# A change to a kernel

A Trainium2 kernel in raw Bass. Each change is traced through the code before it is run; then its result is given, and at the end why.

## The inputs

From the reference program:

~~~python
kernel_name = 'mk_seq_preln_d1_jaxref_r4_07a966'
~~~

The reference program's inputs, by name, type and shape:

~~~text
L0_attn_x: float32 [4, 512, 512]
L0_attn_Wq: float32 [512, 512]
L0_attn_bq: float32 [512]
L0_attn_Bq: float32 [16, 512]
L0_attn_Aq: float32 [512, 16]
L0_attn_Wk: float32 [512, 512]
L0_attn_bk: float32 [512]
L0_attn_Bk: float32 [16, 512]
L0_attn_Ak: float32 [512, 16]
L0_attn_Wv: float32 [512, 512]
L0_attn_bv: float32 [512]
L0_attn_Bv: float32 [16, 512]
L0_attn_Av: float32 [512, 16]
L0_attn_Wo: float32 [512, 512]
L0_attn_bo: float32 [512]
L0_attn_Bo: float32 [16, 512]
L0_attn_Ao: float32 [512, 16]
L0_ffn_w_gate: float32 [512, 2048]
L0_ffn_w_up: float32 [512, 2048]
L0_ffn_w_down: float32 [2048, 512]
~~~

## The kernel

This version passes the check below. Parts that the changes do not touch are left out, as marked.

~~~python
from contextlib import ExitStack
import concourse.bass as bass
import concourse.mybir as mybir
P = 128
F32 = mybir.dt.float32
F32R = mybir.dt.float32r
BF16 = mybir.dt.bfloat16
ALU = mybir.AluOpType
ACT = mybir.ActivationFunctionType
AX = mybir.AxisListType
BATCHES, L, D = 4, 512, 512
HEADS, HD, RANK = 16, 32, 16
FF = 2048
KT = D // P
TT = L // P
KK = L // P
GH = P // HD
GROUPS = HEADS // GH
NT = BATCHES * TT
J = 4
SB = FF // (J * P)
LORA = 8.0 / RANK
SCALE = HD ** -0.5
EPS = 1e-5
STACK = 3 * HD
UNITS = KK * GH
LAST = BATCHES - 1
PJ_LN, PJ_V, PJ_O = TT, TT, TT
AT_LN = 0
AT_Q0 = AT_LN + PJ_LN
AT_V = AT_Q0 + 2
AT_Q1 = AT_V + PJ_V
AT_Q = (AT_Q0, AT_Q1, AT_Q1 + 2)
PJ_START = AT_Q1 + 4
PJ_BODY = 2 * GROUPS + PJ_LN + PJ_V + PJ_O
STACK_DMAS = 16 * 3 * GH
M_AFTER = [0, 0] + [1] * 12 + [2, 2]
LN_AFTER = {1: 1, 8: 2, 10: 3}
def pj_use(what, slot=0):
    if what in ("q", "k"):
        return (0, 6, 8, 10)[slot] + (what == "k")
    return {"ln": 2, "v": 12, "o": 16}[what]
def block_kernel(nc, x, wqkvo, lora_b, lora_a, bias_cols, bo_rows, w_gu, w_down, out):
    x2_dram = nc.dram_tensor("x2_dram", [NT, P, D], F32, kind="Internal").ap()
# ... lines 45 to 49 left out
    with ExitStack() as ctx:
        def sb(name, at_kb, shape, dt=F32):
            return nc.alloc_sbuf_tensor_at(name, [P] + shape, dt, offset=start + int(at_kb * 1024))
        def sem(name):
            return ctx.enter_context(nc.semaphore(name))
        w_hi = [sb(f"w_hi_{n}", 16 * i, [KT, D], F32R) for i, n in enumerate("qkvo")]
        w_lo = [sb(f"w_lo_{n}", 16 * i + 8, [KT, D], F32R) for i, n in enumerate("qkvo")]
        w_raw = [sb(f"w_raw_{n}", 16 * i + 8, [KT, D]) for i, n in enumerate("qkvo")]
# ... lines 58 to 60 left out
        Q_HI, Q_LO, K_LO, K_HI = range(4)
        qk_parts1 = sb("qk_parts1", 128, [4, L], F32R)
        x_in = sb("x_in", 88, [2, D])
        x_res = sb("x_res", 92, [2, D])
        probs = sb("probs", 96, [2, GH, L])
        oT_hi = sb("oT_hi", 96, [GROUPS, L], F32R)
        oT_lo = sb("oT_lo", 104, [GROUPS, L], F32R)
        x_all = sb("x_all", 96, [3 * TT, D])
        p_sum = sb("p_sum", 112, [GH, L])
        v_sb = sb("v_sb", 120, [KK, D])
        o_raw = sb("o_raw", 128, [GROUPS, L])
        recip = sb("recip", 136, [L])
        bo_sb = sb("bo_sb", 138, [D])
        stacks = [sb(f"stack{g}", 140 + 16 * g, [2, GH, L], F32R) for g in range(GROUPS)]
        lora_stack = sb("lora_stack", 172, [2, 4, D], F32R)
        lora_raw = sb("lora_raw", 188, [2, 4, D])
        ident = sb("ident", 204, [P])
        row_max = sb("row_max", 204.5, [P], F32R)
        stats = sb("stats", 205, [4, 6])
        mv = sb("mv", 205.25, [NT, 2])
        rstd = sb("rstd", 205.5, [NT])
        neg_half = sb("neg_half", 205.75, [NT])
        var_eps = sb("var_eps", 206, [NT])
        neg_max = sb("neg_max", 206.25, [2, UNITS])
        bias = sb("bias", 206.5, [3, KT])
        ones = sb("ones", 206.75, [HD])
        gu_hi = sb("gu_hi", 0, [J, 2, KT * P], F32R)
        gu_lo = sb("gu_lo", 16, [J, 2, KT * P], F32R)
        gu_raw = sb("gu_raw", 16, [J, 2, KT * P])
# ... lines 90 to 108 left out
        xn2T_lo = sb("xn2T_lo", 172, [KT, NT * P], F32R)
        banks = [ctx.enter_context(nc.psum_tensor(f"bank{i}", [P, 512], F32)) for i in range(8)]
        ps_s, ps_m, ps_pj, ps_o, ps_sum = banks[0:2], banks[2:4], banks[4:6], banks[6], banks[7]
        ps_lora = [banks[i] for i in (0, 1, 6, 7, 2, 3)]
        ps_gate, ps_up, ps_y = banks[0:2], banks[2:4], banks[4:8]
        w_loaded = [sem(f"w_loaded_{n}") for n in "qkvo"]
        x_loaded = [sem(f"x_loaded{b}") for b in range(BATCHES)]
        lora_loaded, bias_loaded, bo_loaded = sem("lora_loaded"), sem("bias_loaded"), sem("bo_loaded")
        consts_ready, ident_zeroed = sem("consts_ready"), sem("ident_zeroed")
        lora_ready, lora_done = sem("lora_ready"), sem("lora_done")
        lora_zeroed, lora_hi, lora_lo = sem("lora_zeroed"), sem("lora_hi"), sem("lora_lo")
        stats_step, var_ready, rstd_ready = sem("stats_step"), sem("var_ready"), sem("rstd_ready")
        w_hi_done, w_lo_done = [[sem(f"w_{part}_done_{n}") for n in "qkvo"] for part in ("hi", "lo")]
        x_in_loaded = [sem(f"x_in_loaded{i}") for i in range(2)]
        xn_ready = sem("xn_ready")
        pj_ready, pj_done = sem("pj_ready"), sem("pj_done")
        xnT_hi_done, qk_hi_done = sem("xnT_hi_done"), sem("qk_hi_done")
# ... lines 126 to 139 left out
        x2_back = [sem(f"x2_back{c}") for c in range(BATCHES)]
        stats2_step, var2_ready, rstd2_ready = sem("stats2_step"), sem("var2_ready"), sem("rstd2_ready")
# ... lines 142 to 148 left out
        out_stored = sem("out_stored")
        def per_batch(body, eng, loop):
            body(0, True, False)
            with loop(1, LAST) as b:
                body(b, False, False)
            body(LAST, False, True)
        def per_block(step, loop):
            step(0, True, False)
            with loop(1, SB - 1) as s:
                step(s, False, False)
            step(SB - 1, False, True)
        def split_lora_lo(eng, ops, half):
            for side, copy in enumerate((2, 1)):
                eng.wait_ge(lora_hi, 2 * half + side + 1)
                if half and side:
                    eng.wait_ge(lora_lo, 3)
                rows, ms = slice(copy * HD, (copy + 1) * HD), slice(2 * half, 2 * half + 2)
                ops.tensor_tensor(lora_stack[rows, side, ms], lora_raw[rows, side, ms],
                                  lora_stack[rows, side, ms].bitcast(F32), ALU.subtract).then_inc(lora_lo, 1)
        def next_group(slot, b):
            return (slot + 1, b) if slot < GROUPS - 1 else (0, b + 1)
        def pj(b, what, slot=0, t=0):
            n = pj_use(what, slot)
            if isinstance(b, int) and b == LAST and what == "o":
                n = 2
            return PJ_START + PJ_BODY * b + n + t, (n + t) % 2
        block = ctx.enter_context(nc.Block())
        @block.sync
        def _(sp):
            sp.dma_start(x_all[:, 0:TT, :], x[:, 0:TT, :]).then_inc(x_loaded[0], 16)
            sp.wait_ge(lora_zeroed, 1)
            for copy in range(3):
                for side, factor in enumerate((lora_b, lora_a)):
                    sp.dma_start(lora_raw[copy * HD:copy * HD + RANK, side], factor).then_inc(lora_loaded, 16)
            for m in range(3):
                sp.dma_start(w_raw[m][:], wqkvo[m]).then_inc(w_loaded[m], 16)
                if m == 0:
                    sp.dma_start(bias[:], bias_cols).then_inc(bias_loaded, 16)
            for b in range(1, BATCHES - 1):
                sp.dma_start(x_all[:, b * TT:(b + 1) * TT, :], x[:, b * TT:(b + 1) * TT, :]).then_inc(x_loaded[b], 16)
            sp.dma_start(w_raw[3][:], wqkvo[3]).then_inc(w_loaded[3], 16)
            sp.wait_ge(xn_ready, TT)
            sp.dma_start(x_all[:, 0:TT, :], x[:, LAST * TT:, :]).then_inc(x_loaded[LAST], 16)
            sp.dma_start(bo_sb[:], bo_rows).then_inc(bo_loaded, 16)
            def held(value):
                return value if isinstance(value, int) else sp.snap(value)
            def stack(g, split, parts=qk_parts):
                sp.wait_ge(pj_done, split)
                for j in range(GH):
                    for row, (of_q, of_k) in enumerate(((Q_HI, K_HI), (Q_HI, K_LO), (Q_LO, K_HI))):
                        sp.dma_start(stacks[g][row * HD:(row + 1) * HD, :, j, :].bitcast(F32),
                                     parts[j * HD:(j + 1) * HD, of_q:of_k + 1:of_k - of_q, :].bitcast(F32))\
                          .then_inc(stack_loaded[g], 16)
            def load_x_in(b, t, transposed):
                at = held(((b + 1) * TT + t) * D)
                sp.wait_ge(pj_ready, transposed)
                sp.dma_start(x_in[:, t % 2, :], x_rows[:, bass.ds(at, D)]).then_inc(x_in_loaded[t % 2], 16)
            for g in range(3):
                if g == 2:
# ... lines 208 to 210 left out
            def body(b, first, last):
                for slot in range(GROUPS):
                    if not last and slot == 0:
                        for t in range(2 if first else 0, TT):
                            load_x_in(b, t, held(pj(b, "ln", 0, t - 2)[0] + 1) if t >= 2 else
                                      held(pj(b - 1, "ln", 0, t + 2)[0] + 1))
                    if slot == 0 or not last:
                        stack((slot + 3) % GROUPS, held(pj(b, "k", slot)[0] + 1))
                    if last and slot == 1:
                        sp.wait_ge(pj_ready, pj(b, "k", 0)[0] + 1)
                        for j in range(J):
                            sp.dma_start(gu_raw[:, j], w_gu[:, 0, j]).then_inc(gu_loaded[j], 16)
                        sp.dma_start(dn_raw[:], w_down[:, 0]).then_inc(dn_loaded, 16)
                        sp.wait_ge(stack_loaded[3], STACK_DMAS * BATCHES)
                        for c in range(BATCHES - 1):
                            if c == BATCHES - 2:
                                for i in range(2):
                                    sp.wait_ge(x2_stored[i], 16 * 2 * (BATCHES - 1))
                            sp.dma_start(y[:, c * TT:(c + 1) * TT, :],
                                         x2_dram[c * TT:(c + 1) * TT].rearrange("t p d -> p t d")).then_inc(x2_back[c], 16)
                for t in range(TT):
                    if t < 2:
                        at, stored = held((b * TT + t) * D), held(32 * b)
                        if not first:
                            sp.wait_ge(x2_stored[t], stored)
                        sp.dma_start(x_res[:, t, :], x_rows[:, bass.ds(at, D)]).then_inc(x_res_loaded[t], 16)
                for t in range(TT):
                    computed, at = held(pj(b, "o", 0, t)[0] + 1), held((b * TT + t) * P * D)
                    sp.wait_ge(pj_done, computed)
                    sp.dma_start(x2_flat[bass.ds(at, P * D)].rearrange("(p d) -> p d", p=P),
                                 x_res[:, t % 2, :]).then_inc(x2_stored[t % 2], 16)
                    if t < 2:
                        at, stored = held((b * TT + t + 2) * D), held(32 * b + 16)
                        sp.wait_ge(x2_stored[t], stored)
                        sp.dma_start(x_res[:, t, :], x_rows[:, bass.ds(at, D)]).then_inc(x_res_loaded[t], 16)
# ... lines 246 to 249 left out
            def block_step(s, first, last):
                if not first:
                    done, at = held(16 * s), held(s * J * D)
                    sp.wait_ge(down_ready, done)
                    sp.dma_start(dn_raw[:].rearrange("p j d -> p (j d)"), w_down_rows[:, bass.ds(at, J * D)]).then_inc(dn_loaded, 16)
                if not last:
                    for j in range(J):
                        done, at = held(16 * s + 12 + j + 1), held(((s + 1) * J + j) * 2 * KT * P)
                        sp.wait_ge(up_ready, done)
                        sp.dma_start(gu_raw[:, j].rearrange("p a n -> p (a n)"), w_gu_rows[:, bass.ds(at, 2 * KT * P)]).then_inc(gu_loaded[j], 16)
# ... lines 260 to 265 left out
        def _(pe):
            def three(dst, a_hi, a_lo, b_hi, b_lo, first, last):
                nc.tensor.matmul(dst, a_hi, b_hi, start=first, stop=False)
                nc.tensor.matmul(dst, a_hi, b_lo, start=False, stop=False)
                return nc.tensor.matmul(dst, a_lo, b_hi, start=False, stop=last)
            def pj_free(use):
                if not isinstance(use, int) or use >= 2:
                    pe.wait_ge(pj_done, use - 1)
            def project_q(m, g, use, bank, tiles=range(KT)):
                if 0 in tiles:
                    pj_free(use)
                for c in tiles:
                    last = three(ps_pj[bank][:], w_hi[m][:, c, g * P:(g + 1) * P], w_lo[m][:, c, g * P:(g + 1) * P],
                                 xnT_hi[:, c, :], xnT_lo[:, c, :], c == 0, c == KT - 1)
                if KT - 1 in tiles:
                    last.then_inc(pj_ready, 1)
            def project_v(t, use, bank):
                pj_free(use)
                for c in range(KT):
                    last = three(ps_pj[bank][:], xnT_hi[:, c, t * P:(t + 1) * P], xnT_lo[:, c, t * P:(t + 1) * P],
                                 w_hi[2][:, c, :], w_lo[2][:, c, :], c == 0, c == KT - 1)
                last.then_inc(pj_ready, 1)
            def transpose_x(t, use, bank):
                pj_free(use)
                for c in range(KT):
                    last = nc.tensor.transpose(ps_pj[bank][:, c * P:(c + 1) * P], x_in[:, t % 2, c * P:(c + 1) * P], ident[:])
                last.then_inc(pj_ready, 1)
            def maxima_tile(g, u, n):
                j, t = u // TT, u % TT
                if not isinstance(n, int) or n >= 2:
                    pe.wait_ge(m_done, n - 1)
                nc.tensor.matmul(ps_m[u % 2][:], stacks[g][0:STACK, 0, j, t * P:(t + 1) * P], stacks[g][0:STACK, 1, j, :],
                                 start=True, stop=True).then_inc(m_ready, 1)
            def transpose_max(group):
                pe.wait_ge(m_done, UNITS * (group + 1))
                if not isinstance(group, int) or group >= 2:
                    pe.wait_ge(recip_done, group - 1)
                nc.tensor.transpose(ps_sum[0:UNITS, 0:P], neg_max_of(group), ident[:]).then_inc(maxT_ready, 1)
            def neg_max_of(group):
                return neg_max[:, GPAR[0], :]
            GPAR = [0]
            def lora(uses):
                for n in uses:
                    m, c = n // KT, n % KT
                    if n >= len(ps_lora):
                        pe.wait_ge(lora_done, n - len(ps_lora) + 1)
                    pe.wait_ge(lora_lo, 2 * (m // 2 + 1))
                    nc.tensor.matmul(ps_lora[n % len(ps_lora)][:], lora_stack[0:STACK, 0, m, c * P:(c + 1) * P],
                                     lora_stack[0:STACK, 1, m, :],
                                     start=True, stop=True).then_inc(lora_ready, 1)
            lora(range(0, 6))
            pe.wait_ge(consts_ready, 3)
            for t in range(TT):
                pe.wait_ge(xn_ready, t + 1)
                transpose_x(t, AT_LN + t, (AT_LN + t) % 2)
            lora(range(6, 10))
# ... lines 322 to 421 left out
            def transpose_xn2(c):
                for t in range(TT):
                    if c == 0 and t == 0:
                        pe.wait_ge(pj_done, pj(LAST, "o", 0, TT - 1)[0] + 1)
                    if c >= 3:
                        pe.wait_ge(y_done, TT * (c - 3) + t + 1)
                    pe.wait_ge(xn2_ready, TT * c + t + 1)
                    for k in range(KT):
                        mm = nc.tensor.transpose(ps_y[t][:, k * P:(k + 1) * P], xn2[:, t, k * P:(k + 1) * P], ident[:])
                    mm.then_inc(xn2T_ready, 1)
            def down(q, s, c):
                if c == 0:
                    pe.wait_ge(ffw_lo, 5 * s + 5)
                pe.wait_ge(hT_lo_done, q + 1)
                pe.wait_ge(hT_hi_done, q + 1)
                for t in range(TT):
                    if not isinstance(q, int) or q >= 1:
                        pe.wait_ge(y_done, TT * (q - 1) + t + 1)
                    for j in range(J):
                        mm = three(ps_y[t][:], hT_hi[:, j, t * P:(t + 1) * P], hT_lo[:, j, t * P:(t + 1) * P],
                                   dn_hi[:, j, :], dn_lo[:, j, :], j == 0, j == J - 1)
                    mm.then_inc(down_ready, 1)
            transpose_xn2(0)
            def block_step(s, first, last):
                for c in range(BATCHES):
# ... lines 447 to 463 left out
                    if first and c >= 1:
                        pe.wait_ge(xn2T_done, min(TT * (c + 2), NT))
                    if c:
                        down(q - 1, s, c - 1)
                    elif not first:
                        down(q - 1, s - 1, BATCHES - 1)
            per_block(block_step, pe.Fori)
            down(NT - 1, SB - 1, BATCHES - 1)
        @block.gpsimd
        def _(pool):
            nc.gpsimd.memset(ident[:], 0.0).then_inc(ident_zeroed, 1)
            nc.gpsimd.memset(neg_half[:], -0.5).then_inc(consts_ready, 1)
            nc.gpsimd.memset(ones[:], 1.0).then_inc(consts_ready, 1)
            pool.wait_ge(ident_zeroed, 1)
            nc.gpsimd.affine_select(out=ident[:], in_=ident[:], compare_op=ALU.not_equal, fill=1.0, base=0,
                                    pattern=[[-1, P]], channel_multiplier=1).then_inc(consts_ready, 1)
            def inverse_deviation(b):
                pool.wait_ge(var_ready, b + 1)
                at = slice(b * TT, (b + 1) * TT)
                nc.gpsimd.tensor_tensor(rstd[:, at], var_eps[:, at], neg_half[:, at], ALU.pow).then_inc(rstd_ready, 1)
            def weight_lo(m):
                for c in range(KT):
                    pool.wait_ge(w_hi_done[m], c + 1)
                    nc.gpsimd.tensor_tensor(w_lo[m][:, c], w_raw[m][:, c], w_hi[m][:, c].bitcast(F32), ALU.subtract)\
                      .then_inc(w_lo_done[m], 1)
            for g in range(GROUPS):
                pool.wait_ge(consts_ready, 3 + g)
                nc.gpsimd.memset(stacks[g][STACK:STACK + 1, 1, :, :].bitcast(F32), 1.0).then_inc(consts_ready, 1)
            pool.wait_ge(consts_ready, 3 + GROUPS)
            inverse_deviation(0)
            pool.wait_ge(rstd_ready, 1)
            split_lora_lo(pool, nc.gpsimd, 1)
            pool.wait_ge(lora_lo, 4)
            weight_lo(0)
            weight_lo(2)
            inverse_deviation(1)
            inverse_deviation(2)
            weight_lo(3)
            inverse_deviation(3)
            def body(b, first, last):
                for slot in range(GROUPS):
                    group = GROUPS * b + slot
                    for kt in range(1, KK - 1):
                        for j in range(GH):
                            pool.wait_ge(exp_done, UNITS * group + GH * kt + j + 1)
                            if kt == 1:
                                if not isinstance(group, int) or group >= 1:
                                    pool.wait_ge(sum_ready, group)
                                a = probs[:, 0, j, :]
                            else:
                                pool.wait_ge(psum_added, 2 * GH * group + GH * (kt - 2) + j + 1)
                                a = p_sum[:, j, :]
                            nc.gpsimd.tensor_tensor(p_sum[:, j, :], a, probs[:, kt % 2, j, :], ALU.add).then_inc(psum_added, 1)
                if first:
                    pool.wait_ge(bo_loaded, 16)
                for t in range(TT):
                    pool.wait_ge(x_res_loaded[t % 2], 32 * b + 16 * (t // 2 + 1))
                    nc.gpsimd.tensor_tensor(x_res[:, t % 2, :], x_res[:, t % 2, :], bo_sb[:], ALU.add).then_inc(x_res_ready, 1)
            per_batch(body, pool, pool.Fori)
            def split_gu(s, j):
                pool.wait_ge(ffw_hi, 5 * s + j + 1)
                nc.gpsimd.tensor_tensor(gu_lo[:, j], gu_raw[:, j], gu_hi[:, j].bitcast(F32), ALU.subtract).then_inc(ffw_lo, 1)
            def split_dn(s):
                pool.wait_ge(ffw_hi, 5 * s + 5)
                nc.gpsimd.tensor_tensor(dn_lo[:], dn_raw[:], dn_hi[:].bitcast(F32), ALU.subtract).then_inc(ffw_lo, 1)
            def pow2(c):
                pool.wait_ge(var2_ready, c + 1)
                nc.gpsimd.tensor_tensor(rstd[:, 0:TT], var_eps[:, 0:TT], neg_half[:, 0:TT], ALU.pow).then_inc(rstd2_ready, 1)
            for j in range(J):
                split_gu(0, j)
# ... lines 534 to 537 left out
            def block_step(s, first, last):
                if not first:
                    split_dn(s)
                if not last:
                    for j in range(J):
                        split_gu(s + 1, j)
            per_block(block_step, pool.Fori)
        @block.scalar
        def _(act):
            def hi_of(dst, src, bias_col=None):
                if bias_col is None:
                    return nc.scalar.activation(dst, src, ACT.Copy)
                return nc.scalar.activation(dst, src, ACT.Identity, bias=bias_col)
            def xnT_part(t, use, bank):
                act.wait_ge(pj_ready, use + 1)
                hi_of(xnT_hi[:, :, t * P:(t + 1) * P],
                      ps_pj[bank][:].rearrange("p (c n) -> p c n", c=KT)).then_inc(xnT_hi_done, 1)
            def qk_part(m, g, use, bank, parts=qk_parts):
                act.wait_ge(pj_ready, use + 1)
                hi_of(parts[:, (Q_HI, K_HI)[m], :], ps_pj[bank][:], bias[:, m, g:g + 1]).then_inc(qk_hi_done, 1)
            def max_row(slot, group):
                act.wait_ge(maxT_ready, group + 1)
                if not isinstance(group, int) or group >= 1:
                    act.wait_ge(row_loaded, 16 * group)
                hi_of(row_max[0:UNITS, :], ps_sum[0:UNITS, 0:P]).then_inc(maxT_done, 1)
                act.wait_ge(maxT_done, group + 1)
                act.dma_start(stacks[slot][STACK:STACK + 1, 0, :, :].bitcast(F32), row_max[0:UNITS, :].bitcast(F32))\
                   .then_inc(row_loaded, 16)
            def weight_hi(m):
                for c in range(KT):
                    act.wait_ge(lora_done, KT * m + c + 1)
                    hi_of(w_hi[m][:, c], w_raw[m][:, c]).then_inc(w_hi_done[m], 1)
            act.wait_ge(lora_loaded, 16 * 6)
            for half in range(2):
                for side in range(2):
                    hi_of(lora_stack[0:STACK, side, 2 * half:2 * half + 2], lora_raw[0:STACK, side, 2 * half:2 * half + 2]).then_inc(lora_hi, 1)
            weight_hi(0)
            for t in range(TT):
                xnT_part(t, AT_LN + t, (AT_LN + t) % 2)
            weight_hi(1)
            act.wait_ge(bias_loaded, 16)
            weight_hi(2)
            qk_part(0, 0, AT_Q[0], AT_Q[0] % 2)
            qk_part(1, 0, AT_Q[0] + 1, (AT_Q[0] + 1) % 2)
            qk_part(0, 1, AT_Q[1], AT_Q[1] % 2, qk_parts1)
            qk_part(1, 1, AT_Q[1] + 1, (AT_Q[1] + 1) % 2, qk_parts1)
            max_row(0, 0)
            weight_hi(3)
            act.wait_ge(stack_loaded[0], STACK_DMAS)
            qk_part(0, 2, AT_Q[2], AT_Q[2] % 2)
            qk_part(1, 2, AT_Q[2] + 1, (AT_Q[2] + 1) % 2)
            act.wait_ge(var_ready, BATCHES)
            def body(b, first, last):
                for slot in range(GROUPS):
                    group = GROUPS * b + slot
                    nslot, nb = next_group(slot, b)
                    maxima = not (last and slot == GROUPS - 1)
                    for u in range(UNITS):
                        kt, j = u // GH, u % GH
                        n = UNITS * group + u
                        act.wait_ge(s_ready, n + 1)
                        if not (first and slot == 0 and kt < 2):
                            if j == 0:
                                act.wait_ge(pv_done, KK * group + kt - 1)
                            if kt == 1:
                                if j == 0:
                                    act.wait_ge(sum_ready, group)
                            else:
                                act.wait_ge(psum_added, 2 * GH * group + (j + 1 if kt else j + 1 - GH))
                        nc.scalar.activation(probs[:, kt % 2, j, :], ps_s[u % 2][:], ACT.Exp, scale=SCALE).then_inc(exp_done, 1)
                        if slot == 1 and not last and u in LN_AFTER:
                            xnT_part(LN_AFTER[u], *pj(b, "ln", 0, LN_AFTER[u]))
                    if maxima:
                        max_row(nslot, group + 1)
                    if slot == 0 or not last:
                        prev = (slot + 2) % GROUPS
                        act.wait_ge(stack_loaded[prev], STACK_DMAS * (b + (1 if slot < 2 else 2)))
                        qk_part(0, (slot + 3) % GROUPS, *pj(b, "q", slot))
                        qk_part(1, (slot + 3) % GROUPS, *pj(b, "k", slot))
                    if slot == 0 and not last:
                        xnT_part(0, *pj(b, "ln", 0, 0))
                    if last and slot == 2:
                        ffn_weights(0)
                act.wait_ge(o_raw_done, GROUPS * (b + 1))
                for g in range(GROUPS):
                    hi_of(oT_hi[:, g, :], o_raw[:, g, :], bias[:, 2, g:g + 1]).then_inc(oT_hi_done, 1)
            def gu_hi_part(s, j):
                act.wait_ge(gu_loaded[j], 16 * (s + 1))
                hi_of(gu_hi[:, j], gu_raw[:, j]).then_inc(ffw_hi, 1)
            def dn_hi_part(s):
                act.wait_ge(dn_loaded, 16 * (s + 1))
                hi_of(dn_hi[:], dn_raw[:]).then_inc(ffw_hi, 1)
            def ffn_weights(s):
                for j in range(J):
                    gu_hi_part(s, j)
                dn_hi_part(s)
            per_batch(body, act, act.Fori)
            def xn2T_part(c):
                for t in range(TT):
                    act.wait_ge(xn2T_ready, TT * c + t + 1)
                    hi_of(xn2T_hi[:, :, c * L + t * P:c * L + (t + 1) * P],
                          ps_y[t][:].rearrange("p (c n) -> p c n", c=KT)).then_inc(xn2T_hi_done, 1)
            xn2T_part(0)
            def block_step(s, first, last):
                for c in range(BATCHES):
                    q = BATCHES * s + c
                    def gate(j):
                        n = J * q + j
                        act.wait_ge(gate_ready, n + 1)
                        if not first or n >= 2:
                            act.wait_ge(h_ready, n - 1)
                        nc.scalar.activation(silu[:, j % 2, :], ps_gate[j % 2][:], ACT.Silu).then_inc(silu_done, 1)
                    def size(j):
                        act.wait_ge(h_ready, J * q + j + 1)
                        if not first or c >= 1:
                            act.wait_ge(mask_step, 10 * (q - 1) + 3)
                        nc.scalar.activation(h_abs[:, j, :], h[:, j, :], ACT.Abs).then_inc(abs_done, 1)
                    gate(0)
# ... lines 656 to 672 left out
                    if not first or c >= 1:
                        act.wait_ge(down_ready, TT * q)
                    act.wait_ge(h_kept, J * (q + 1))
                    hi_of(hT_hi[:], h[:]).then_inc(hT_hi_done, 1)
            per_block(block_step, act.Fori)
        @block.vector
        def _(dve):
            def statistics(src, step, var_sem, mean_at, loaded, count):
                dve.wait_ge(loaded, 16)
                for t in range(TT):
                    nc.vector.bn_stats(stats[:, t, :], src(t)).then_inc(step, 1)
                for t in range(TT):
                    dve.wait_ge(step, (2 * TT) * count + t + 1)
                    nc.vector.bn_aggr(mv[:, mean_at + t, :], stats[:, t, :]).then_inc(step, 1)
                dve.wait_ge(step, (2 * TT) * (count + 1))
                nc.vector.tensor_scalar(var_eps[:, mean_at:mean_at + TT], mv[:, mean_at:mean_at + TT, 1], EPS, None,
                                        ALU.add).then_inc(var_sem, 1)
            def normalise(dst, src, mean, r):
                return nc.vector.tensor_scalar(dst, src, mean, r, ALU.subtract, ALU.mult)
            def xnT_part(t, use, bank, n):
                dve.wait_ge(xnT_hi_done, n + 1)
                nc.vector.tensor_tensor(xnT_lo[:, :, t * P:(t + 1) * P],
                                        ps_pj[bank][:].rearrange("p (c n) -> p c n", c=KT),
                                        xnT_hi[:, :, t * P:(t + 1) * P].bitcast(F32), ALU.subtract).then_inc(pj_done, 1)
            def qk_part(m, g, bank, n, parts=qk_parts):
                dve.wait_ge(qk_hi_done, n + 1)
                nc.vector.scalar_tensor_tensor(parts[:, (Q_LO, K_LO)[m], :], ps_pj[bank][:], bias[:, m, g:g + 1],
                                               parts[:, (Q_HI, K_HI)[m], :].bitcast(F32), ALU.add, ALU.subtract).then_inc(pj_done, 1)
            def v_part(t, use, bank):
                dve.wait_ge(pj_ready, use + 1)
                nc.vector.tensor_copy(v_sb[:, t, :], ps_pj[bank][:]).then_inc(pj_done, 1)
            def reduce(u, n, par):
                dve.wait_ge(m_ready, n + 1)
                nc.vector.tensor_reduce(neg_max[:, par, u:u + 1], ps_m[u % 2][:], AX.X, ALU.max, negate=True).then_inc(m_done, 1)
            def lora_part(m):
                dve.wait_ge(w_loaded[m], 16)
                for c in range(KT):
                    n = KT * m + c
                    dve.wait_ge(lora_ready, n + 1)
                    nc.vector.scalar_tensor_tensor(w_raw[m][:, c, :], ps_lora[n % len(ps_lora)][:], LORA, w_raw[m][:, c, :],
                                                   ALU.mult, ALU.add).then_inc(lora_done, 1)
            def batch_statistics(b):
                statistics(lambda t: x_all[:, b % 3 * TT + t, :], stats_step, var_ready, b * TT, x_loaded[b], b)
            nc.vector.memset(lora_raw[0:STACK], 0.0).then_inc(lora_zeroed, 1)
            split_lora_lo(dve, nc.vector, 0)
            batch_statistics(0)
            lora_part(0)
            dve.wait_ge(rstd_ready, 1)
            for t in range(2):
                normalise(x_in[:, t, :], x_all[:, t, :], mv[:, t, 0:1], rstd[:, t:t + 1]).then_inc(xn_ready, 1)
            for t in range(TT):
                xnT_part(t, AT_LN + t, (AT_LN + t) % 2, t)
                if t < 2:
                    normalise(x_in[:, t, :], x_all[:, t + 2, :], mv[:, t + 2, 0:1], rstd[:, t + 2:t + 3]).then_inc(xn_ready, 1)
            lora_part(1)
            for c in range(KT):
                dve.wait_ge(w_hi_done[1], c + 1)
                nc.vector.tensor_tensor(w_lo[1][:, c], w_raw[1][:, c], w_hi[1][:, c].bitcast(F32), ALU.subtract)\
                  .then_inc(w_lo_done[1], 1)
            dve.wait_ge(bias_loaded, 16)
            lora_part(2)
            qk_part(0, 0, AT_Q[0] % 2, 0)
            qk_part(1, 0, (AT_Q[0] + 1) % 2, 1)
            batch_statistics(1)
            for t in range(TT):
                v_part(t, AT_V + t, (AT_V + t) % 2)
            batch_statistics(2)
            lora_part(3)
            for u in range(UNITS):
                reduce(u, u, 0)
                if u == 9:
                    qk_part(0, 1, AT_Q[1] % 2, 2, qk_parts1)
            qk_part(1, 1, (AT_Q[1] + 1) % 2, 3, qk_parts1)
            batch_statistics(3)
            qk_part(0, 2, AT_Q[2] % 2, 4)
            qk_part(1, 2, (AT_Q[2] + 1) % 2, 5)
            def body(b, first, last):
                for slot in range(GROUPS):
                    group = GROUPS * b + slot
                    maxima = not (last and slot == GROUPS - 1)
                    m_next = 0
                    if slot == 0 and first:
                        dve.wait_ge(rstd_ready, BATCHES)
                    for u in range(UNITS):
                        if slot == 1 and not last and u in LN_AFTER:
                            t = LN_AFTER[u]
                            ln_use, bank = pj(b, "ln", 0, t)
                            xnT_part(t, ln_use, bank, TT * (b + 1) + t)
                        if slot < 2 and not last and u in (6, 7):
                            next_tile(b, 2 * slot + u - 6)
                        if maxima:
                            for _ in range(M_AFTER[u]):
                                reduce(m_next, UNITS * (group + 1) + m_next, (slot + 1) % 2)
                                m_next += 1
                    dve.wait_ge(sum_ready, group + 1)
                    nc.vector.reciprocal(recip[:], ps_sum[:]).then_inc(recip_done, 1)
                    dve.wait_ge(recip_done, group + 1)
                    if slot == 0 and not first:
                        dve.wait_ge(oT_hi_done, GROUPS * b)
                    nc.vector.tensor_tensor(o_raw[:, slot, :], ps_o[:], recip[:], ALU.mult).then_inc(o_raw_done, 1)
                    if slot == 0 or not last:
                        for m, what in enumerate("qk"):
                            qk_part(m, (slot + 3) % GROUPS, pj(b, what, slot)[1], 6 + 8 * b + 2 * slot + m)
                    if slot == 0 and not last:
                        xnT_part(0, *pj(b, "ln", 0, 0), TT * (b + 1))
                for g in range(GROUPS):
                    if not last and g < 3:
                        v_part(g, *pj(b, "v", 0, g))
                    dve.wait_ge(oT_hi_done, GROUPS * b + g + 1)
                    nc.vector.scalar_tensor_tensor(oT_lo[:, g, :], o_raw[:, g, :], bias[:, 2, g:g + 1],
                                                   oT_hi[:, g, :].bitcast(F32), ALU.add, ALU.subtract).then_inc(oT_lo_done, 1)
                if not last:
                    v_part(3, *pj(b, "v", 0, 3))
                for t in range(TT):
                    o_use, bank = pj(b, "o", 0, t)
                    dve.wait_ge(pj_ready, o_use + 1)
                    dve.wait_ge(x_res_ready, TT * b + t + 1)
                    nc.vector.tensor_tensor(x_res[:, t % 2, :], ps_pj[bank][:], x_res[:, t % 2, :], ALU.add).then_inc(pj_done, 1)
            def next_tile(b, t):
                at = (b + 1) * TT + t
                dve.wait_ge(x_in_loaded[t % 2], 32 * b + 16 * (t // 2 + 1))
                normalise(x_in[:, t % 2, :], x_in[:, t % 2, :], mv[:, bass.ds(at, 1), 0], rstd[:, bass.ds(at, 1)]).then_inc(xn_ready, 1)
            per_batch(body, dve, dve.Fori)
            def norm2(c):
                statistics(lambda t: y[:, c * TT + t, :], stats2_step, var2_ready, 0, x2_back[c], c)
                dve.wait_ge(rstd2_ready, c + 1)
                for t in range(TT):
                    if c:
                        dve.wait_ge(xn2T_ready, TT * (c - 1) + t + 1)
                    normalise(xn2[:, t, :], y[:, c * TT + t, :], mv[:, t, 0:1], rstd[:, t:t + 1]).then_inc(xn2_ready, 1)
            def xn2T_part(c):
                for t in range(TT):
                    dve.wait_ge(xn2T_hi_done, TT * c + t + 1)
                    at = slice(c * L + t * P, c * L + (t + 1) * P)
                    nc.vector.tensor_tensor(xn2T_lo[:, :, at], ps_y[t][:].rearrange("p (c n) -> p c n", c=KT),
                                            xn2T_hi[:, :, at].bitcast(F32), ALU.subtract).then_inc(xn2T_done, 1)
            norm2(0)
            xn2T_part(0)
            def add_down(q, c):
                for t in range(TT):
                    dve.wait_ge(down_ready, TT * q + t + 1)
                    nc.vector.tensor_tensor(y[:, c * TT + t, :], ps_y[t][:], y[:, c * TT + t, :], ALU.add).then_inc(y_done, 1)
            def block_step(s, first, last):
                for c in range(BATCHES):
# ... lines 817 to 819 left out
                    for j in range(J):
# ... lines 821 to 823 left out
                        if j == 0 and not (first and c == 0):
                            dve.wait_ge(hT_hi_done, q)
                            dve.wait_ge(hT_lo_done, q)
                        nc.vector.tensor_tensor(h[:, j, :], ps_up[j % 2][:], silu[:, j % 2, :], ALU.mult).then_inc(h_ready, 1)
                        if first and j == 1 and c < BATCHES - 1:
                            xn2T_part(c + 1)
                    step = 10 * q
                    dve.wait_ge(abs_done, J * (q + 1))
                    nc.vector.tensor_tensor(pair_max[:], h_abs[:, 0:J:2, :], h_abs[:, 1:J:2, :], ALU.max).then_inc(mask_step, 1)
                    nc.vector.tensor_tensor(pair_min[:], h_abs[:, 0:J:2, :], h_abs[:, 1:J:2, :], ALU.min).then_inc(mask_step, 1)
                    nc.vector.tensor_tensor(first_wins[:], h_abs[:, 0:J:2, :], h_abs[:, 1:J:2, :], ALU.is_ge).then_inc(mask_step, 1)
                    dve.wait_ge(mask_step, step + 2)
                    nc.vector.tensor_tensor(both_01[:], pair_min[:, 0, :], pair_max[:, 1, :], ALU.is_ge).then_inc(mask_step, 1)
                    nc.vector.tensor_tensor(both_23[:], pair_min[:, 1, :], pair_max[:, 0, :], ALU.is_gt).then_inc(mask_step, 1)
                    dve.wait_ge(mask_step, step + 5)
                    nc.vector.tensor_tensor(tilt[:], both_01[:], both_23[:], ALU.subtract).then_inc(mask_step, 1)
                    dve.wait_ge(mask_step, step + 6)
                    for i in range(2):
# ... lines 842 to 856 left out
def kernel(**inputs):
# ... lines 858 to 875 left out
    args = [nc.dram_tensor(k, v.shape, mybir.dt.from_np(v.dtype), kind="ExternalInput").ap() for k, v in arrays.items()]
    out = nc.dram_tensor("x_out", (P, NT, D), F32, kind="ExternalOutput").ap()
# ... lines 878 to 882 left out
~~~

## The check

Each version is built for the chip and then run in the instruction-level simulator with its race detector on. The run must end, and the outputs must be finite and agree with the reference within bounds. A version can fail by a data race, a semaphore race, a deadlock, NaN or inf, wrong values, a read of memory that it has not written, or a refusal by the build. The simulator fills memory that was never written with NaN and refuses most reads of bytes that still belong to an earlier tile.

## Change 1, to the kernel above

~~~diff
--- before.py
+++ after.py
@@ -35,7 +35,8 @@
 PJ_BODY = 2 * GROUPS + PJ_LN + PJ_V + PJ_O
 STACK_DMAS = 16 * 3 * GH
 M_AFTER = [0, 0] + [1] * 12 + [2, 2]
-LN_AFTER = {1: 1, 8: 2, 10: 3}
+LN_AFTER = {1: 1, 11: 2, 13: 3}
+STATS_AFTER, NORMALISE_AFTER = (3, 6), (9, 9)
 def pj_use(what, slot=0):
     if what in ("q", "k"):
         return (0, 6, 8, 10)[slot] + (what == "k")
@@ -65,7 +66,7 @@
         probs = sb("probs", 96, [2, GH, L])
         oT_hi = sb("oT_hi", 96, [GROUPS, L], F32R)
         oT_lo = sb("oT_lo", 104, [GROUPS, L], F32R)
-        x_all = sb("x_all", 96, [3 * TT, D])
+        x_first = sb("x_first", 96, [TT, D])
         p_sum = sb("p_sum", 112, [GH, L])
         v_sb = sb("v_sb", 120, [KK, D])
         o_raw = sb("o_raw", 128, [GROUPS, L])
@@ -77,10 +78,10 @@
         ident = sb("ident", 204, [P])
         row_max = sb("row_max", 204.5, [P], F32R)
         stats = sb("stats", 205, [4, 6])
-        mv = sb("mv", 205.25, [NT, 2])
-        rstd = sb("rstd", 205.5, [NT])
-        neg_half = sb("neg_half", 205.75, [NT])
-        var_eps = sb("var_eps", 206, [NT])
+        mv = sb("mv", 205.25, [TT, 2])
+        rstd = sb("rstd", 205.5, [TT])
+        neg_half = sb("neg_half", 205.75, [TT])
+        var_eps = sb("var_eps", 206, [TT])
         neg_max = sb("neg_max", 206.25, [2, UNITS])
         bias = sb("bias", 206.5, [3, KT])
         ones = sb("ones", 206.75, [HD])
@@ -112,11 +113,12 @@
         ps_lora = [banks[i] for i in (0, 1, 6, 7, 2, 3)]
         ps_gate, ps_up, ps_y = banks[0:2], banks[2:4], banks[4:8]
         w_loaded = [sem(f"w_loaded_{n}") for n in "qkvo"]
-        x_loaded = [sem(f"x_loaded{b}") for b in range(BATCHES)]
+        x_first_loaded = sem("x_first_loaded")
         lora_loaded, bias_loaded, bo_loaded = sem("lora_loaded"), sem("bias_loaded"), sem("bo_loaded")
         consts_ready, ident_zeroed = sem("consts_ready"), sem("ident_zeroed")
         lora_ready, lora_done = sem("lora_ready"), sem("lora_done")
-        lora_zeroed, lora_hi, lora_lo = sem("lora_zeroed"), sem("lora_hi"), sem("lora_lo")
+        lora_zeroed = [sem(f"lora_zeroed{side}") for side in range(2)]
+        lora_hi, lora_lo = sem("lora_hi"), sem("lora_lo")
         stats_step, var_ready, rstd_ready = sem("stats_step"), sem("var_ready"), sem("rstd_ready")
         w_hi_done, w_lo_done = [[sem(f"w_{part}_done_{n}") for n in "qkvo"] for part in ("hi", "lo")]
         x_in_loaded = [sem(f"x_in_loaded{i}") for i in range(2)]
@@ -175,20 +177,16 @@
         block = ctx.enter_context(nc.Block())
         @block.sync
         def _(sp):
-            sp.dma_start(x_all[:, 0:TT, :], x[:, 0:TT, :]).then_inc(x_loaded[0], 16)
-            sp.wait_ge(lora_zeroed, 1)
+            sp.dma_start(x_first[:], x[:, 0:TT, :]).then_inc(x_first_loaded, 16)
+            for side in range(2):
+                sp.wait_ge(lora_zeroed[side], 1)
             for copy in range(3):
                 for side, factor in enumerate((lora_b, lora_a)):
                     sp.dma_start(lora_raw[copy * HD:copy * HD + RANK, side], factor).then_inc(lora_loaded, 16)
-            for m in range(3):
+            for m in range(4):
                 sp.dma_start(w_raw[m][:], wqkvo[m]).then_inc(w_loaded[m], 16)
                 if m == 0:
                     sp.dma_start(bias[:], bias_cols).then_inc(bias_loaded, 16)
-            for b in range(1, BATCHES - 1):
-                sp.dma_start(x_all[:, b * TT:(b + 1) * TT, :], x[:, b * TT:(b + 1) * TT, :]).then_inc(x_loaded[b], 16)
-            sp.dma_start(w_raw[3][:], wqkvo[3]).then_inc(w_loaded[3], 16)
-            sp.wait_ge(xn_ready, TT)
-            sp.dma_start(x_all[:, 0:TT, :], x[:, LAST * TT:, :]).then_inc(x_loaded[LAST], 16)
             sp.dma_start(bo_sb[:], bo_rows).then_inc(bo_loaded, 16)
             def held(value):
                 return value if isinstance(value, int) else sp.snap(value)
@@ -472,14 +470,15 @@
         @block.gpsimd
         def _(pool):
             nc.gpsimd.memset(ident[:], 0.0).then_inc(ident_zeroed, 1)
+            nc.gpsimd.memset(lora_raw[0:STACK, 1], 0.0).then_inc(lora_zeroed[1], 1)
+            pool.wait_ge(lora_zeroed[1], 1)
             nc.gpsimd.memset(neg_half[:], -0.5).then_inc(consts_ready, 1)
             nc.gpsimd.memset(ones[:], 1.0).then_inc(consts_ready, 1)
             pool.wait_ge(ident_zeroed, 1)
             nc.gpsimd.affine_select(out=ident[:], in_=ident[:], compare_op=ALU.not_equal, fill=1.0, base=0,
                                     pattern=[[-1, P]], channel_multiplier=1).then_inc(consts_ready, 1)
-            def inverse_deviation(b):
-                pool.wait_ge(var_ready, b + 1)
-                at = slice(b * TT, (b + 1) * TT)
+            def inverse_deviation(n, at):
+                pool.wait_ge(var_ready, n + 1)
                 nc.gpsimd.tensor_tensor(rstd[:, at], var_eps[:, at], neg_half[:, at], ALU.pow).then_inc(rstd_ready, 1)
             def weight_lo(m):
                 for c in range(KT):
@@ -490,19 +489,18 @@
                 pool.wait_ge(consts_ready, 3 + g)
                 nc.gpsimd.memset(stacks[g][STACK:STACK + 1, 1, :, :].bitcast(F32), 1.0).then_inc(consts_ready, 1)
             pool.wait_ge(consts_ready, 3 + GROUPS)
-            inverse_deviation(0)
+            inverse_deviation(0, slice(0, TT))
             pool.wait_ge(rstd_ready, 1)
             split_lora_lo(pool, nc.gpsimd, 1)
             pool.wait_ge(lora_lo, 4)
             weight_lo(0)
             weight_lo(2)
-            inverse_deviation(1)
-            inverse_deviation(2)
             weight_lo(3)
-            inverse_deviation(3)
             def body(b, first, last):
                 for slot in range(GROUPS):
                     group = GROUPS * b + slot
+                    if slot < 2 and not last:
+                        inverse_deviation(2 * b + slot + 1, slice(2 * slot, 2 * slot + 2))
                     for kt in range(1, KK - 1):
                         for j in range(GH):
                             pool.wait_ge(exp_done, UNITS * group + GH * kt + j + 1)
@@ -586,7 +584,6 @@
             act.wait_ge(stack_loaded[0], STACK_DMAS)
             qk_part(0, 2, AT_Q[2], AT_Q[2] % 2)
             qk_part(1, 2, AT_Q[2] + 1, (AT_Q[2] + 1) % 2)
-            act.wait_ge(var_ready, BATCHES)
             def body(b, first, last):
                 for slot in range(GROUPS):
                     group = GROUPS * b + slot
@@ -677,16 +674,17 @@
             per_block(block_step, act.Fori)
         @block.vector
         def _(dve):
-            def statistics(src, step, var_sem, mean_at, loaded, count):
-                dve.wait_ge(loaded, 16)
-                for t in range(TT):
+            def statistics(src, step, var_sem, loaded, count, tiles=range(TT), arrived=16):
+                n = len(tiles)
+                dve.wait_ge(loaded, arrived)
+                for t in tiles:
                     nc.vector.bn_stats(stats[:, t, :], src(t)).then_inc(step, 1)
-                for t in range(TT):
-                    dve.wait_ge(step, (2 * TT) * count + t + 1)
-                    nc.vector.bn_aggr(mv[:, mean_at + t, :], stats[:, t, :]).then_inc(step, 1)
-                dve.wait_ge(step, (2 * TT) * (count + 1))
-                nc.vector.tensor_scalar(var_eps[:, mean_at:mean_at + TT], mv[:, mean_at:mean_at + TT, 1], EPS, None,
-                                        ALU.add).then_inc(var_sem, 1)
+                for i, t in enumerate(tiles):
+                    dve.wait_ge(step, count + i + 1)
+                    nc.vector.bn_aggr(mv[:, t, :], stats[:, t, :]).then_inc(step, 1)
+                dve.wait_ge(step, count + 2 * n)
+                at = slice(tiles[0], tiles[0] + n)
+                nc.vector.tensor_scalar(var_eps[:, at], mv[:, at, 1], EPS, None, ALU.add).then_inc(var_sem, 1)
             def normalise(dst, src, mean, r):
                 return nc.vector.tensor_scalar(dst, src, mean, r, ALU.subtract, ALU.mult)
             def xnT_part(t, use, bank, n):
@@ -711,19 +709,17 @@
                     dve.wait_ge(lora_ready, n + 1)
                     nc.vector.scalar_tensor_tensor(w_raw[m][:, c, :], ps_lora[n % len(ps_lora)][:], LORA, w_raw[m][:, c, :],
                                                    ALU.mult, ALU.add).then_inc(lora_done, 1)
-            def batch_statistics(b):
-                statistics(lambda t: x_all[:, b % 3 * TT + t, :], stats_step, var_ready, b * TT, x_loaded[b], b)
-            nc.vector.memset(lora_raw[0:STACK], 0.0).then_inc(lora_zeroed, 1)
+            nc.vector.memset(lora_raw[0:STACK, 0], 0.0).then_inc(lora_zeroed[0], 1)
+            statistics(lambda t: x_first[:, t, :], stats_step, var_ready, x_first_loaded, 0)
             split_lora_lo(dve, nc.vector, 0)
-            batch_statistics(0)
             lora_part(0)
             dve.wait_ge(rstd_ready, 1)
             for t in range(2):
-                normalise(x_in[:, t, :], x_all[:, t, :], mv[:, t, 0:1], rstd[:, t:t + 1]).then_inc(xn_ready, 1)
+                normalise(x_in[:, t, :], x_first[:, t, :], mv[:, t, 0:1], rstd[:, t:t + 1]).then_inc(xn_ready, 1)
             for t in range(TT):
                 xnT_part(t, AT_LN + t, (AT_LN + t) % 2, t)
                 if t < 2:
-                    normalise(x_in[:, t, :], x_all[:, t + 2, :], mv[:, t + 2, 0:1], rstd[:, t + 2:t + 3]).then_inc(xn_ready, 1)
+                    normalise(x_in[:, t, :], x_first[:, t + 2, :], mv[:, t + 2, 0:1], rstd[:, t + 2:t + 3]).then_inc(xn_ready, 1)
             lora_part(1)
             for c in range(KT):
                 dve.wait_ge(w_hi_done[1], c + 1)
@@ -733,17 +729,14 @@
             lora_part(2)
             qk_part(0, 0, AT_Q[0] % 2, 0)
             qk_part(1, 0, (AT_Q[0] + 1) % 2, 1)
-            batch_statistics(1)
             for t in range(TT):
                 v_part(t, AT_V + t, (AT_V + t) % 2)
-            batch_statistics(2)
             lora_part(3)
             for u in range(UNITS):
                 reduce(u, u, 0)
                 if u == 9:
                     qk_part(0, 1, AT_Q[1] % 2, 2, qk_parts1)
             qk_part(1, 1, (AT_Q[1] + 1) % 2, 3, qk_parts1)
-            batch_statistics(3)
             qk_part(0, 2, AT_Q[2] % 2, 4)
             qk_part(1, 2, (AT_Q[2] + 1) % 2, 5)
             def body(b, first, last):
@@ -751,15 +744,15 @@
                     group = GROUPS * b + slot
                     maxima = not (last and slot == GROUPS - 1)
                     m_next = 0
-                    if slot == 0 and first:
-                        dve.wait_ge(rstd_ready, BATCHES)
                     for u in range(UNITS):
                         if slot == 1 and not last and u in LN_AFTER:
                             t = LN_AFTER[u]
                             ln_use, bank = pj(b, "ln", 0, t)
                             xnT_part(t, ln_use, bank, TT * (b + 1) + t)
-                        if slot < 2 and not last and u in (6, 7):
-                            next_tile(b, 2 * slot + u - 6)
+                        if slot < 2 and not last and u == STATS_AFTER[slot]:
+                            next_statistics(b, slot)
+                        if slot < 2 and not last and u == NORMALISE_AFTER[slot]:
+                            next_normalise(b, slot)
                         if maxima:
                             for _ in range(M_AFTER[u]):
                                 reduce(m_next, UNITS * (group + 1) + m_next, (slot + 1) % 2)
@@ -788,13 +781,17 @@
                     dve.wait_ge(pj_ready, o_use + 1)
                     dve.wait_ge(x_res_ready, TT * b + t + 1)
                     nc.vector.tensor_tensor(x_res[:, t % 2, :], ps_pj[bank][:], x_res[:, t % 2, :], ALU.add).then_inc(pj_done, 1)
-            def next_tile(b, t):
-                at = (b + 1) * TT + t
-                dve.wait_ge(x_in_loaded[t % 2], 32 * b + 16 * (t // 2 + 1))
-                normalise(x_in[:, t % 2, :], x_in[:, t % 2, :], mv[:, bass.ds(at, 1), 0], rstd[:, bass.ds(at, 1)]).then_inc(xn_ready, 1)
+            def next_statistics(b, pair):
+                dve.wait_ge(x_in_loaded[1], 32 * b + 16 * (pair + 1))
+                statistics(lambda t: x_in[:, t % 2, :], stats_step, var_ready, x_in_loaded[0], 2 * TT * (b + 1) + TT * pair,
+                           range(2 * pair, 2 * pair + 2), 32 * b + 16 * (pair + 1))
+            def next_normalise(b, pair):
+                dve.wait_ge(rstd_ready, 2 * b + pair + 2)
+                for t in range(2 * pair, 2 * pair + 2):
+                    normalise(x_in[:, t % 2, :], x_in[:, t % 2, :], mv[:, t, 0:1], rstd[:, t:t + 1]).then_inc(xn_ready, 1)
             per_batch(body, dve, dve.Fori)
             def norm2(c):
-                statistics(lambda t: y[:, c * TT + t, :], stats2_step, var2_ready, 0, x2_back[c], c)
+                statistics(lambda t: y[:, c * TT + t, :], stats2_step, var2_ready, x2_back[c], 2 * TT * c)
                 dve.wait_ge(rstd2_ready, c + 1)
                 for t in range(TT):
                     if c:
~~~

### Trace

1. Hunks in the order of the diff.
- Constants: `LN_AFTER` becomes `{1: 1, 11: 2, 13: 3}`; `STATS_AFTER` and `NORMALISE_AFTER` are new.
- Buffers: `x_all` (24 KiB at 96) becomes `x_first` (8 KiB at 96); `mv`, `rstd`, `neg_half`, `var_eps` shrink to four tiles.
- Semaphores: `x_first_loaded` replaces `x_loaded[]`; `lora_zeroed` becomes two.
- SP: one x load, two zero waits, four weight loads in a row, no `xn_ready` wait.
- Pool: it clears `lora_raw[0:STACK, 1]`; `inverse_deviation(n, at)` moves into slots 0 and 1 of the body.
- ACT: `act.wait_ge(var_ready, BATCHES)` is removed.
- DVE: `statistics` takes tiles and a count; the first statistics now stand before `split_lora_lo(dve, nc.vector, 0)`; later batches use `next_statistics` and `next_normalise` on `x_in`; `norm2` passes `2 * TT * c`.

2. Does the smaller 96 KiB region collide with `probs`? `x_first` covers 96 to 104 and `probs` 96 to 112. The first `Exp` follows `s_ready`. PE earlier passes `pe.wait_ge(xn_ready, t + 1)` up to 4, which comes after all four reads of `x_first` by `normalise`. The `bn_stats` reads are awaited through `step`. The removed ACT wait is not needed for this region. `p_sum` at 112 no longer overlaps any x buffer.

3. Are the LoRA zeros complete before the factors land? DVE clears side 0 and increments `lora_zeroed[0]`; Pool clears side 1 and increments `lora_zeroed[1]`. SP waits for both before its six loads. ACT reads after `lora_loaded` reaches 96, so it sees both clears as well. Closed by `sp.wait_ge(lora_zeroed[side], 1)`. The early `w_raw[3]` load writes 56 to 64 KiB, and `bo_sb` occupies 138 to 140; neither needed the old `xn_ready` wait among the printed buffers.

4. Counts of `stats_step`. The first batch adds 4 + 4 = 8. For b=0, pair 0 has count 8, waits 9, 10 and 12; pair 1 has count 12, waits 13, 14 and 16. For b=1 the counts are 16 and 20; for b=2, 24 and 28. The last batch prepares none. `norm2` uses 0, 8, 16, 24 on its own semaphore. All agree.

5. Counts of `var_ready` and `rstd_ready`. Both reach 1 in the prologue. Pool at b=0, slot 0 waits `var_ready` 2 and makes `rstd_ready` 2; `next_normalise` waits 2. Slot 1 uses 3. At b=2, slot 1 the value is 7 on both sides. For reuse, DVE rewrites `var_eps[:, 0:2]` only after it has waited for the earlier pow. Pool rewrites `rstd` after a later DVE `var_ready`; the old normalised tile has meanwhile gone through `xn_ready`, PE, ACT's `xnT_hi_done` and a DVE wait. No open write remains.

6. `x_in`: pair 0 of b=0 waits both load semaphores at 16, pair 1 at 32, and b=1 at 48 and 64. SP loads tile t of the second pair only after transpose t-2 raises `pj_ready`, so a later load cannot fill the earlier count. `bn_stats` reads are awaited before the in-place normalise.

7. Can the new Pool wait block the body? In slot 1 Pool waits for DVE at u=6, which has needed reductions 0 to 3. ACT can issue exps up to u=7 without this group's additions, and u=8 needs the first. Printed waits make no cycle. DVE's tile 2 normalise at u=9 has needed reductions 0 to 6, and its xnT part at u=11 reductions 0 to 8. PE's placement of these transposes and projections lies in lines 322 to 421, left out, so that interleaving cannot be judged.

8. Now the moved prologue line. `lora_lo` has two producers. DVE runs `split_lora_lo(dve, nc.vector, 0)`: side 0 waits `lora_hi` 1, side 1 waits `lora_hi` 2, each adds 1. Pool runs half 1: side 0 waits `lora_hi` 3 and adds 1; side 1 waits `lora_hi` 4 and `lora_lo` 3. PE waits `pe.wait_ge(lora_lo, 2 * (m // 2 + 1))`, which is 2 for m=0 and m=1. That 2 must mean the two DVE increments.

9. What ordered Pool's third increment after DVE's two? Before the change DVE ran the splits, then `batch_statistics(0)`. Pool ran `inverse_deviation(0)`, waiting `var_ready` 1, before its split. So `var_ready` carried DVE's two splits to Pool. After the change `statistics(... x_first_loaded, 0)` precedes the splits. `var_ready` 1 now says nothing about them.

10. Does another wait replace that order? Pool's path to half 1, side 0 is `lora_zeroed[1]`, `ident_zeroed`, `consts_ready`, `var_ready` 1, `rstd_ready` 1 and `lora_hi` 3. ACT raises `lora_hi` to 4 after `lora_loaded` alone; it waits for no split. The guard `if half and side:` skips side 0. DVE waits for nothing from Pool there. Hence these increments are unordered: DVE side 0, Pool side 0, DVE side 1 is allowed. PE's wait at 2 is then met by one DVE and one Pool increment, while DVE has yet to finish `lora_stack[HD:2*HD, 1, 0:2]`.

11. What follows on PE? `lora(range(0, 6))` takes m=0 and m=1, reading both sides of half 0. With that interleaving its first matmul reads side 1 rows 32 to 63 unordered against DVE's subtraction. The Trainium skill's page on the big picture says that engines run independently and synchronise only through semaphores, so no queue order helps between Pool and DVE. Pool's side-1 wait at 3 and PE's wait at 4 need all earlier increments and stay sound. The wait at 2 does not.

12. Other neighbours: `mv[:, at, 1]` over two tiles is an ordinary strided SBUF operand, and the static `[P, 1]` scalars are legal for DVE. The buffers only shrink, so space is not at issue.

13. The chief fault is the ambiguous `lora_lo` wait. It is present in the dependency structure on every run and sits in the prologue, before any possible problem in the hidden body interleaving. The data race on `lora_stack` is its consequence and needs a particular timing. The forecast is a semaphore race.

Verdict before the run: it fails with a semaphore race (chance of passing: 7 in 100).

### Result

The version failed with a semaphore race.

~~~text
SemaphoreRace: Pool (I-4895) increments semaphore 115:lora_lo from 2 to 3 and is not ordered after PE (I-578)'s wait for it >= 2, which can be met by DVE (I-6998) (incremented it to 1), DVE (I-7000) (incremented it to 2) and also by DVE (I-6998) (incremented it to 1) and this update: on hardware the wait may pass after either.
~~~

## Trying a fix

Steps 8 to 10 found it: Pool's half 1, side 0 increment of lora_lo (I-4895, 2 to 3) may replace DVE's I-7000 in meeting PE's wait for 2 (I-578). The repair must order it after both DVE increments; a Pool wait for lora_lo 2 keeps the statistics first.

~~~diff
--- before.py
+++ after.py
@@ -163,6 +163,6 @@
             for side, copy in enumerate((2, 1)):
                 eng.wait_ge(lora_hi, 2 * half + side + 1)
-                if half and side:
-                    eng.wait_ge(lora_lo, 3)
+                if half:
+                    eng.wait_ge(lora_lo, 2 + side)
                 rows, ms = slice(copy * HD, (copy + 1) * HD), slice(2 * half, 2 * half + 2)
                 ops.tensor_tensor(lora_stack[rows, side, ms], lora_raw[rows, side, ms],
~~~

Pool now adds its third increment only after both DVE increments, so PE's wait for 2 has one meaning; the waits for 3 and 4 keep their counts. DVE's splits depend on ACT's lora_hi and on nothing from Pool after its zero fill, so no cycle arises. No space is added. The remaining risk is the order of PE's transposes and maxima in the left-out body lines, against the later normalisation, which this first fault may have hidden. Chance of passing: 84 in 100.

The patched version passed the check.

The pass confirms that the guard on both Pool additions clears the reported race and that no other fault shows under the check; the patched version was not run on a chip. The patch cures the fault and keeps the moved statistics. It gives up the overlap of Pool's half 1, side 0, with DVE's half 0, although the two write different parts of `lora_stack`. A separate count for each half, touching the `lora_lo` declaration and every wait, would keep that overlap. So "must" in the text before the patch is too strict: with a separate count, or with Pool's third increment ordered after PE's wait, the race would be gone too.

## Why change 1 failed

The deciding rule is the one in the message: a wait must not be satisfiable by different increments. A later increment is harmless when it is ordered after the wait, or after the increments that the wait counted; Pool's third was ordered after neither.

Before the change the order of DVE's own code protected the wait: the splits came ahead of `batch_statistics(0)`, so `var_ready` 1 in `inverse_deviation(0)` covered them.

A chip can be harmed (not run). With the interleaving of step 10 PE can read side 1, rows 32 to 63, of `lora_stack` before DVE's second subtraction finishes.

The trace in hindsight. Steps 8 to 10 decided it. Step 1 is false in "four weight loads in a row": the bias load stands between the first and second. Step 10's "DVE waits for nothing from Pool there" is too wide: `lora_hi` follows `lora_loaded`, which follows Pool's `lora_zeroed[1]`; no Pool split is among those, so the finding stands. Step 2's use of `s_ready` and step 7's doubt about interleaving rest on left-out PE lines. The pass of the patched version settles step 7 for the simulator, since the patch leaves that body code alone.

To carry over. When a change moves a signalling instruction ahead of other work on its engine, list what later waits on that signal used to imply. Check above all any semaphore with two producers whose intermediate count stands for one of them.
